# A change to a kernel

A Trainium2 kernel in raw Bass. Each change is traced through the code before it is run; then its result is given, and at the end why.

## The inputs

From the reference program:

~~~python
kernel_name = 'mk_hybrid_d1_jaxref_r8_0cd0e3'
~~~

The reference program's inputs, by name, type and shape:

~~~text
L0_attn_a_x: float32 [4, 512, 128]
L0_attn_a_proj_w: float32 [2, 128, 512]
L0_attn_a_proj_b: float32 [2, 512]
L0_attn_a_reto_w: float32 [2, 128, 128]
L0_attn_a_reto_b: float32 [2, 128]
L0_attn_a_ln1_g: float32 [2, 128]
L0_attn_a_ln1_b: float32 [2, 128]
L0_attn_a_ln2_g: float32 [2, 128]
L0_attn_a_ln2_b: float32 [2, 128]
L0_attn_a_ffn1_w: float32 [2, 128, 512]
L0_attn_a_ffn1_b: float32 [2, 512]
L0_attn_a_ffn2_w: float32 [2, 512, 128]
L0_attn_a_ffn2_b: float32 [2, 128]
L0_attn_a_lnf_g: float32 [128]
L0_attn_a_lnf_b: float32 [128]
L0_attn_b_Wq: float32 [16, 128, 8]
L0_attn_b_Wk: float32 [16, 128, 8]
L0_attn_b_Wv: float32 [16, 128, 8]
L0_attn_b_Wo: float32 [128, 128]
L0_attn_b_bo: float32 [128]
L0_ffn_gate_w: float32 [128, 8]
L0_ffn_w1: float32 [8, 128, 512]
L0_ffn_w3: float32 [8, 128, 512]
L0_ffn_w2: float32 [8, 512, 128]
~~~

## The kernel

This version passes the check below. Parts that the changes do not touch are left out, as marked.

~~~python
from contextlib import ExitStack
import numpy as np
import concourse.bass as bass
from concourse import mybir
ALU = mybir.AluOpType
ACT = mybir.ActivationFunctionType
F32 = mybir.dt.float32
BF16 = mybir.dt.bfloat16
F16 = mybir.dt.float16
I32 = mybir.dt.int32
AX_X = mybir.AxisListType.X
P = 128
D = 128
NT = 16
SEQ = 4
TPS = NT // SEQ
L = TPS * P
LAYERS = 2
H = 16
HD = D // H
# ... lines 21 to 28 left out
NP3 = 3
KQ = NP3 * NP3 * HD
# ... lines 31 to 44 left out
PICKS = 2
NTL = PICKS * NT + E - 1
# ... lines 47 to 58 left out
def constants():
# ... lines 60 to 75 left out
    c[:, C_TOK:C_TOK + NT] = FIRST + PICKS * (P * np.arange(NT)[None, :] + i[:, None])
# ... lines 77 to 90 left out
def stat_plan():
# ... lines 92 to 101 left out
    return {key: b for b, key in enumerate(plan)}
# ... lines 103 to 117 left out
def ring_plan():
# ... lines 119 to 145 left out
    return {key: k for k, key in enumerate(plan)}
# ... lines 147 to 165 left out
def pair_plan():
    plan = LEAD_USES + [use for s in range(SEQ) for v in range(NV) for use in slot_uses(s, v)] + LAST_USES
    return {key: k for k, key in enumerate(plan)}
# ... lines 169 to 174 left out
def mixer_kernel(nc, a_x, a_const, a_decay, a_proj_w, a_proj_bc, a_proj_bq, a_kv_b, a_reto_w, a_reto_b, a_lng, a_lnb,
                 a_lnf, a_ffn1_w, a_ffn1_b, a_ffn2_w, a_ffn2_b, a_wqkv, a_wo, a_bo,
                 a_gate_w, a_w1, a_w3, a_w2, a_out):
    with ExitStack() as ctx:
# ... lines 179 to 182 left out
        def sem(name):
            return ctx.enter_context(nc.semaphore(name))
# ... lines 185 to 206 left out
        w2b = tuple(w.rearrange("p (f n) -> p f n", f=FB)
                    for w in (ffn_w[:, 0, 0, :], ffn_w[:, 0, 1, :], ffn_w[:, 1, 1, :]))
        xb = proj_w[:, :, :].rearrange("p l n -> p (l n)")[:, 0:XB * XROW].rearrange(
            "p (b c) -> p b c", b=XB)
        x16 = kv_b[:, :, :].rearrange("p l n -> p (l n)")[:, 0:2 * D].bitcast(F16).rearrange(
            "p (b c) -> p b c", b=2)
        X = sb("X", [P, NT, D])
        R = sb("R", [P, NT, D])
        xn = sb("xn", [P, NT, D])
        xT = sb("xT", [P, 2, L])
        str_ = sb("str_", [P, TPS, 6])
        mvr = sb("mvr", [P, 2, TPS, 2])
        nrm = sb("nrm", [P, 2, 4, TPS])
        st6 = sb("st6", [P, 2 * TPS, 6])
        mv = sb("mv", [P, 2 * TPS, 2])
        rs = sb("rs", [P, 3, 2 * TPS])
        pm = sb("pm", [P, 4, 8 * P])
        pt = pm[:, :, :].rearrange("p b (k n) -> p b k n", k=2)
        pmf = pm[:, :, :].rearrange("p b n -> p (b n)")
        eT = pmf[:, 0:2 * F].rearrange("p (a f n) -> p a f n", a=2, f=FB)
# ... lines 227 to 234 stand in the diff
            "p (j b g a x) -> p j b g a x", j=TPS, b=2, g=2, a=NG)
        work = va[:, :, :, :].rearrange("p j a x -> p (j a x)")
        sxT = work[:, 0:2 * L].rearrange("p (a n) -> p a n", a=2)
        qgT = work[:, 2 * L:4 * L].rearrange("p (a n) -> p a n", a=2)
        vp = work[:, 4 * L:4 * L + 2 * NG * 40 * HG].rearrange("p (b a x) -> p b a x", b=2, a=NG)
        xrow1 = work[:, 4 * L:4 * L + NT * XROW].rearrange("p (t c) -> p t c", t=NT)
        ysb = work[:, 4 * L + NT * XROW:4 * L + NT * XROW + YB * D].rearrange("p (b n) -> p b n", b=YB)
        qkf = sb("qkf", [P, 2, L])
        qkt_att = R[:, 0:2 * TPS, :].rearrange("p (a i) n -> p a (i n)", a=2)
        qkp = sb("qkp", [P, NP3, 2, L], BF16)
        qst = sb("qst", [P, 2, H * L], BF16)
        kst = sb("kst", [P, 2, H * L], BF16)
        qx = kst[:, 1, :].bitcast(F32).rearrange("p (b j n) -> p b j n", b=2, j=HG)
        kf = qkp[:, :, :, :].rearrange("p i q n -> p (i q n)").bitcast(F32)[:, 0:2 * L].rearrange(
            "p (b n) -> p b n", b=2)
        hT = qst[:, 1, :].bitcast(F32).rearrange("p (a f n) -> p a f n", a=2, f=FB)
        raw = tuple(stack[:, 0, :].bitcast(F32) for stack in (qst, kst))
        stage = tuple(raw[2 * e // E][:, e % (E // 2) * 2 * F:(e % (E // 2) + 1) * 2 * F] for e in range(E))
        all_sums = wall32[:, 0:2 * F]
        xrow0 = raw[0][:, 0:NT * XROW].rearrange("p (t c) -> p t c", t=NT)
        vs = sb("vs", [P, 2, TPS * D])
        fills = vs[0:KS - KQ, 0, :]
# ... lines 257 to 271 left out
        mxT = late[0:NP3 * HG, 3 * L:3 * L + L // 2].bitcast(BF16)
        mxf = late[:, 3 * L + L // 2:3 * L + L // 2 + TPS * NP3 * HG].rearrange("p (i w) -> p i w", i=TPS)
# ... lines 274 to 277 left out
        scratch = tuple(R[:, c * TPS:(c + 1) * TPS, :].rearrange("p k n -> p (k n)") for c in (0, 2))
# ... lines 279 to 286 left out
        sl = sb("sl", [P, PICKS, TPS])
        idx = sb("idx", [P, NT, PICKS], I32)
        e2 = sb("e2", [P, 2, TPS])
        w12 = sb("w12", [P, NT, PICKS])
        slot_ = [x[:, 0:TPS * E].rearrange("p (k e) -> p k e", k=TPS) for x in scratch]
        hit_ = [x[:, TPS * E:TPS * E * (1 + PICKS)].rearrange("p (r k e) -> p r k e", r=PICKS, k=TPS)
                for x in scratch]
        tail = late[:, L:2 * L]
        after = tail[:, 0:NTL * E].rearrange("p (t e) -> p t e", e=E)
# ... lines 296 to 315 left out
        mxb = sb("mxb", [P, TPS, NP3, HG], BF16)
# ... lines 317 to 319 left out
        parts_dram = nc.dram_tensor("parts_dram", (2, 2, 5, P, L), BF16, kind="Internal").ap()
        rows_dram = nc.dram_tensor("rows_dram", (SPARE + P, XROW), F32, kind="Internal").ap()
        outs_dram = nc.dram_tensor("outs_dram", (FIRST + 2 * PICKS * ROWS, D), F32, kind="Internal").ap()
# ... lines 323 to 356 left out
        idf_sb = sem("idf_sb")
        y_out = [sem(f"y_out{b}") for b in range(YB)]
        yk_in = [sem(f"yk_in{b}") for b in range(4)]
        out_done = sem("out_done")
        filled = sem("filled")
        stack_fill = sem("stack_fill")
        parts_out = sem("parts_out")
        st_in = [[sem(f"st_in{b}_{g}") for g in range(NG)] for b in range(2)]
        st_zero = (sem("st_zeroa"), sem("st_zerob"))
        max_in = sem("max_in")
        v_chain = sem("v_chain")
        p_chain = sem("p_chain")
        xn_ready = sem("xn_ready")
        first_sb = sem("first_sb")
        stats_sb = sem("stats_sb")
        nrm_sb = sem("nrm_sb")
        xn_act = sem("xn_act")
        ring_ps = sem("ring_ps")
        ring_sb = (sem("ring_sba"), sem("ring_sbb"))
        pair_ps = sem("pair_ps")
# ... lines 377 to 382 stand in the diff
        kv_sb = sem("kv_sb")
        vp_sb = sem("vp_sb")
        kg_sb = sem("kg_sb")
        sc_ps = sem("sc_ps")
        pm_sb = sem("pm_sb")
        re_ps = sem("re_ps")
        rg_sb = sem("rg_sb")
        dst_sb = sem("dst_sb")
        state_sb = sem("state_sb")
        ro_ps = sem("ro_ps")
        ro_up = sem("ro_up")
        reto_added = sem("reto_added")
        ffn2_added = sem("ffn2_added")
        bo_added = sem("bo_added")
        shift_sb = sem("shift_sb")
        lg_d = sem("lg_d")
        routed = sem("routed")
        va_zero = sem("va_zero")
        lg_e = sem("lg_e")
        w_hi = sem("w_hi")
        w_lo = sem("w_lo")
# ... lines 404 to 408 left out
        m2_up = sem("m2_up")
# ... lines 410 to 418 left out
        A = LAYERS * SEQ
        def wait_ring(eng, *key):
            eng.wait_ge(freed(*key), RING[key] // 2 + 1)
        def freed(*key):
            return ring_sb[RING[key] % 2]
        def wait_pair(eng, *key):
            eng.wait_ge(pair_sb[PAIR[key] % 2], PAIR[key] // 2 + 1)
# ... lines 426 to 435 left out
        def wait_front(eng, what, c):
            if c >= A + 2:
                wait_pair(eng, what, c - A)
            else:
                wait_ring(eng, *front_key(what, c))
        @block.sync
        def _(sp):
            x_t = a_x.rearrange("(t p) d -> p t d", p=P)
            sp.dma_start(X[:, 0:TPS, :], x_t[:, 0:TPS, :]).then_inc(in_x[0], 16)
            sp.dma_start(lng[:, :], a_lng).then_inc(in_ret, 16)
            sp.dma_start(lnb[:, :], a_lnb).then_inc(in_ret, 16)
            sp.dma_start(proj_bc[:, :, :], a_proj_bc.rearrange("p (l c) -> p l c", l=LAYERS)).then_inc(in_ret, 16)
            sp.dma_start(proj_bq[:, :, :], a_proj_bq.rearrange("p (l j) -> p l j", l=LAYERS)).then_inc(in_ret, 16)
            sp.dma_start(proj_w[:, :, :], a_proj_w.rearrange("l d n -> d l n")).then_inc(in_ret, 16)
            sp.dma_start(kv_b[:, :, :], a_kv_b.partition_broadcast(P)).then_inc(in_ret, 16)
            for s in (2, 3):
                sp.dma_start(X[:, TPS * s:TPS * s + TPS, :], x_t[:, TPS * s:TPS * s + TPS, :]).then_inc(in_x[s], 16)
            sp.dma_start(reto_w[:, :, :], a_reto_w.rearrange("l d n -> d l n")).then_inc(in_reto, 16)
            sp.dma_start(reto_b[:, :, :], a_reto_b.partition_broadcast(P)).then_inc(in_reto, 16)
            sp.dma_start(lnf[:, :, :], a_lnf.partition_broadcast(P)).then_inc(in_ffn, 16)
            sp.dma_start(ffn1_w, a_ffn1_w.rearrange("l d n -> d l n")).then_inc(in_ffn, 16)
            sp.dma_start(ffn1_b[:, :, :], a_ffn1_b.rearrange("p (l f) -> p l f", l=LAYERS)).then_inc(in_ffn, 16)
            for layer in range(LAYERS):
                sp.dma_start(ffn2_w[:, layer, :, :],
                             a_ffn2_w[layer].rearrange("(f p) n -> p f n", p=P)).then_inc(in_ffn, 16)
            sp.dma_start(ffn2_b[:, :, :], a_ffn2_b.partition_broadcast(P)).then_inc(in_ffn, 16)
            sp.dma_start(gate_w[:, :], a_gate_w).then_inc(in_ffn, 16)
# ... lines 463 to 475 stand in the diff
                sp.dma_start(parts_dram[b, :, 2].rearrange("q p n -> p q n"), qkp[:, 2, :, :]).then_inc(parts_out, 16)
                sp.wait_ge(parts_out, 4 * 16 * (s + 1))
# ... lines 478 to 486 stand in the diff
                        for stack, which, first in ((qst, 0, 0), (kst, 1, u)):
                            part = parts_dram[b, which, first:first + NP3].rearrange("i p n -> (i p) n")
                            part = part.rearrange("(k h) n -> k (h n)", h=H)
                            sp.dma_start(stack[r, b, o], part[:, o]).then_inc(st_in[b][g], 16)
            def largest_weights():
                sp.wait_ge(w_max, E)
                sp.dma_start(amax_dram, amax[:, :]).then_inc(amax_out, 16)
                sp.wait_ge(amax_out, 16)
                sp.dma_start(all_sums.rearrange("p (r e) -> p r e", e=E),
                             amax_dram.partition_broadcast(P)).then_inc(amax_in, 16)
            def pad_rows():
                sp.wait_ge(pad_sb, 2)
                sp.dma_start(rows_dram.rearrange("(b p) c -> p b c", p=P),
                             pad[:, :].unsqueeze(1).to_broadcast([P, SPARE // P + 1, XROW])).then_inc(pad_out, 16)
            def experts(m):
                def rows_in(n):
                    k = m * NTL + n
                    if k >= XB:
                        sp.wait_ge(xt_ps, k - XB + 1)
                        sp.wait_ge(ids_sb, k - XB + 1)
                    code = sp.value_load(codes[0:1, n:n + 1], min_val=0, max_val=E * SPARE + E - 1)
                    expert = sp.snap(code % E)
                    row = sp.snap(code // E)
                    sp.dma_start(xb[:, k % XB, :], rows_dram[bass.ds(row, P), :]).then_inc(x_in[k % XB], 16)
                    return expert
                def w2_load(n, e):
                    k = m * NTL + n
                    if k >= WB2:
                        sp.wait_ge(m2_ps, k - WB2 + 1)
                    sp.dma_start(w2b[k % WB2], a_w2[bass.ds(e, 1), :, :].rearrange("a (f p) d -> p (a f) d", p=P)
                                 ).then_inc(w2_in[k % WB2], 16)
                sp.wait_ge(tables, m + 1)
                sp.wait_ge(rows_out, 16 * PICKS * NT * (m + 1))
                expert = [rows_in(n) for n in range(AHEAD)]
                for n in range(NTL):
                    w2_load(n, expert[n])
                    if (m, n) == (0, 2):
                        sp.dma_start(bo[:, :], a_bo.partition_broadcast(P)).then_inc(in_att, 16)
                    if n + AHEAD < NTL:
                        expert.append(rows_in(n + AHEAD))
                for b in range(YB):
                    sp.wait_ge(y_out[b], 16 * len(range(b, (m + 1) * NTL, YB)))
# ... lines 529 to 537 stand in the diff
            sp.wait_ge(w_lo, E)
            sp.wait_ge(sc_ps, 2 * LAST)
            sp.wait_ge(stats_sb, STAT[(LNM1, SEQ - 1)] + 1)
            sp.dma_start(wqkv, a_wqkv.rearrange("c d n -> d c n")).then_inc(in_att, 16)
            sp.dma_start(wo, a_wo).then_inc(in_att, 16)
            experts(0)
            for s in range(SEQ):
                stacks(s)
            experts(1)
            o_t = a_out.rearrange("(t p) d -> p t d", p=P)
            for s in range(SEQ):
                sp.wait_ge(m2_up, SEQ + s + 1)
                sp.dma_start(o_t[:, TPS * s:TPS * s + TPS, :], X[:, TPS * s:TPS * s + TPS, :]).then_inc(out_done, 16)
            sp.wait_ge(out_done, 16 * SEQ)
        @block.gpsimd
        def _(pool):
            nc.gpsimd.memset(vp, 0.0).then_inc(filled, 1)
            pool.wait_ge(filled, 1)
            def constant_rows():
                nc.gpsimd.memset(fills, 0.0).then_inc(filled, 1)
                pool.wait_ge(filled, 2)
                nc.gpsimd.memset(ones[0:NP3, :], 1.0).then_inc(filled, 1)
            def part_rests(s):
                pool.wait_ge(q3_sb, s)
                wait_front(pool, "k", A + s)
                nc.gpsimd.tensor_tensor(qkt_att, qkf[:, :, :], qkp[:, 0, :, :], ALU.subtract).then_inc(qt_sb, 1)
                pool.wait_ge(q2_sb, s + 1)
                nc.gpsimd.tensor_tensor(qkp[:, 2, :, :], qkt_att, qkp[:, 1, :, :], ALU.subtract).then_inc(q3_sb, 1)
            def link(ins):
                p_chain_n[0] += 1
                ins.then_inc(p_chain, 1)
                pool.wait_ge(p_chain, p_chain_n[0])
# ... lines 570 to 591 left out
            def add_reto(c):
# ... lines 593 to 596 left out
                add_bias(R, c % SEQ, reto_b[:, c // SEQ, :]).then_inc(reto_added, 1)
            def add_ffn2(c):
                pool.wait_ge(xn_act, STAT[ln_up(c)] + 1)
                add_bias(R, c % SEQ, ffn2_b[:, c // SEQ, :]).then_inc(ffn2_added, 1)
            def add_bo(s):
                pool.wait_ge(in_att, in_att_n)
                pool.wait_ge(xn_act, STAT[(LNC, s)] + 1)
                add_bias(X, s, bo[:, :]).then_inc(bo_added, 1)
# ... lines 605 to 613 left out
            def add_shift(s):
                r = slice(TPS * s, TPS * s + TPS)
                pool.wait_ge(xn_ready, s + 1)
                nc.gpsimd.tensor_tensor(X[:, r, :], X[:, r, :], lnf[:, 1, :].unsqueeze(1).to_broadcast([P, TPS, D]),
                                        ALU.add).then_inc(shift_sb, 1)
            def scatter_rows(m, s):
# ... lines 620 to 625 left out
                for k in range(TPS):
                    t = TPS * s + k
                    for r in range(PICKS):
# ... lines 629 to 692 left out
        def _(dve):
            chain = [0]
            def link(ins):
                chain[0] += 1
                ins.then_inc(v_chain, 1)
                dve.wait_ge(v_chain, chain[0])
            def bc(ap, shape, axis):
                return ap.unsqueeze(axis).to_broadcast(shape)
            def first_sums(s):
                for k in range(TPS):
                    ins = nc.vector.bn_stats(st6[:, k, :], X[:, TPS * s + k, :])
# ... lines 704 to 707 left out
            def first_factors(s):
# ... lines 709 to 720 left out
                for out, o in ((xn, TPS), (R, 0)):
                    for k in range(TPS):
                        t = TPS * s + k
                        ins = nc.vector.tensor_scalar(out[:, t, :], X[:, t, :], mv[:, k, 0:1], y[:, o + k:o + k + 1],
                                                      ALU.subtract, ALU.mult)
                ins.then_inc(xn_ready, 1)
            def inverse_deviations(tiles):
                link(nc.vector.tensor_scalar(rs[:, 0, 0:tiles], mv[:, 0:tiles, 1], EPS, None, ALU.add))
                return inverse_roots(tiles)
            def inverse_roots(tiles):
                v, y, z = (rs[:, i, 0:tiles] for i in range(3))
# ... lines 732 to 754 left out
                if b >= 1:
                    dve.wait_ge(nrm_sb, b)
                if b >= 2:
                    dve.wait_ge(xn_act, b - 1)
                v, y = (nrm[:, b % 2, k, :] for k in range(2))
                link(nc.vector.tensor_scalar(v, mvr[:, b % 2, :, 1], EPS, None, ALU.add))
                link(nc.vector.tensor_scalar(y.bitcast(I32), v.bitcast(I32), -0.5, float(0x5f3759df),
                                             ALU.mult, ALU.add))
            def better_guess(b):
                v, y, z = (nrm[:, b % 2, k, :] for k in range(3))
                link(nc.vector.tensor_tensor(z, y, y, ALU.mult))
                link(nc.vector.scalar_tensor_tensor(out=z, in0=z, scalar=-0.5, in1=v, op0=ALU.mult, op1=ALU.mult))
                link(nc.vector.scalar_tensor_tensor(out=y, in0=z, scalar=1.5, in1=y, op0=ALU.add, op1=ALU.mult))
            def factor_times_mean(b):
                y, w = nrm[:, b % 2, 1, :], nrm[:, b % 2, 3, :]
                nc.vector.scalar_tensor_tensor(out=w, in0=y, scalar=-1.0, in1=mvr[:, b % 2, :, 0], op0=ALU.mult,
                                               op1=ALU.mult).then_inc(nrm_sb, 1)
            def row_sums(src, s):
                for k in range(TPS):
                    ins = nc.vector.bn_stats(st6[:, TPS + k, :], src[:, TPS * s + k, :])
                link(ins)
# ... lines 776 to 785 stand in the diff
                link(nc.vector.tensor_scalar(amax[:, :], amax[:, :], 1e-30, None, ALU.max))
                link(nc.vector.tensor_scalar(wexp[:, :].bitcast(I32), amax[:, :].bitcast(I32), 0x7f800000, None,
                                             ALU.bitwise_and))
                nc.vector.tensor_scalar(wscale[:, :].bitcast(I32), wexp[:, :].bitcast(I32), -1.0,
                                        float(268 << 23), ALU.mult, ALU.add)
                nc.vector.tensor_scalar(winv[:, :].bitcast(I32), wexp[:, :].bitcast(I32), -float(26 << 23), None,
                                        ALU.add).then_inc(w_scaled, 1)
            def low_weight(e):
                dve.wait_ge(w_hi, e + 1)
                nc.vector.scalar_tensor_tensor(
                    out=wall[:, e, 1, :, :].rearrange("p w n -> p (w n)"), in0=stage[e],
                    scalar=wscale[:, e:e + 1], in1=wall[:, e, 0, :, :].rearrange("p w n -> p (w n)"),
                    op0=ALU.mult, op1=ALU.subtract).then_inc(w_lo, 1)
            def blocks():
                def keys_values(t):
                    dve.wait_ge(kv_ps, t + 1)
                    if t >= 2:
                        dve.wait_ge(re_ps, t - 1)
                        dve.wait_ge(kg_sb, t - 1)
                        dve.wait_ge(vp_sb, t - 1)
                    nc.vector.tensor_tensor(kvb[:, t % 2, :], PC[:, 0, 0:2 * D], kv_b[:, t // NT, :],
                                            ALU.add).then_inc(kv_sb, 1)
                def decay_q(c):
# ... lines 809 to 811 left out
                    nc.vector.tensor_tensor(
                        qgT[:, c % 2, :].rearrange("p (t n) -> p t n", t=TPS),
                        qkf[:, c % 2, :].rearrange("p (t n) -> p t n", t=TPS),
                        bc(const[:, C_GQ:C_GQ + P], [P, TPS, P], 1), ALU.mult).then_inc(qg_sb, 1)
                def decay_scores(t, u):
                    dve.wait_ge(sc_ps, 2 * t + u + 1)
                    src = PA if u == 0 else PB
                    nc.vector.tensor_tensor(pm[:, 2 * (t % 2) + u, :],
# ... lines 820 to 847 left out
                def add_out(t):
# ... lines 849 to 851 left out
                    nc.vector.tensor_tensor(R[:, r, :], PC[:, 0, 2 * D:3 * D], R[:, r, :], ALU.add).then_inc(ro_up, 1)
                def sums(t):
                    dve.wait_ge(ro_up, t + 1)
                    ins = nc.vector.bn_stats(str_[:, t % TPS, :], R[:, t % NT, :])
# ... lines 856 to 864 left out
                for t in range(LAST + 2):
# ... lines 866 to 890 left out
                    if u == 0 and 3 <= n < SEQ + 3:
                        row_sums(R, n - 3)
# ... lines 893 to 912 left out
            def add_ffn(c):
# ... lines 914 to 917 left out
                nc.vector.tensor_tensor(R[:, r, :], ring_bank[k % 2][:, :].rearrange("p (k n) -> p k n", k=TPS),
                                        R[:, r, :], ALU.add).then_inc(freed("down", c), 1)
                wait_ring(dve, "down", c)
            def leave_sums(*seqs):
                for i, s in enumerate(seqs):
                    for k in range(TPS):
                        ins = nc.vector.bn_stats(st6[:, TPS * i + k, :], R[:, TPS * s + k, :])
# ... lines 925 to 929 left out
            def leave_rows(*seqs):
                y = rs[:, 1, :]
                for i, s in enumerate(seqs):
                    for k in range(TPS):
                        t = TPS * s + k
                        ins = nc.vector.scalar_tensor_tensor(
                            out=xn[:, t, :], in0=R[:, t, :], scalar=mv[:, TPS * i + k, 0:1], in1=lnf[:, 0, :],
                            op0=ALU.subtract, op1=ALU.mult)
                link(ins)
                dve.wait_ge(shift_sb, seqs[-1] + 1)
                for i, s in enumerate(seqs):
                    for k in range(TPS):
                        t = TPS * s + k
                        ins = nc.vector.scalar_tensor_tensor(
                            out=X[:, t, :], in0=xn[:, t, :], scalar=y[:, TPS * i + k:TPS * i + k + 1],
                            in1=X[:, t, :], op0=ALU.mult, op1=ALU.add)
                link(ins)
                for i, s in enumerate(seqs):
                    for k in range(TPS):
                        ins = nc.vector.bn_stats(st6[:, TPS * i + k, :], X[:, TPS * s + k, :])
# ... lines 950 to 996 left out
            def less_largest(m, s):
# ... lines 998 to 1002 left out
                nc.vector.tensor_tensor(lgd[:, :, :] if m == 1 else all_exps[:, s, :, :], lg[:, :, :], bc(lgm[:, :], [P, TPS, E], 2),
                                        ALU.subtract).then_inc(lg_d, 1)
# ... lines 1005 to 1013 left out
            def ranks(m, s):
# ... lines 1015 to 1020 left out
                nc.vector.tensor_scalar(taken[:, c % 2, :].rearrange("p (k e) -> p k e", k=TPS), ranks_of(m, s),
                                        float(PICKS), None, ALU.is_lt).then_inc(routed, 1)
# ... lines 1023 to 1029 left out
            def all_shares():
# ... lines 1031 to 1036 left out
                link(nc.vector.reciprocal(w12[:, :, 0], total))
                nc.vector.tensor_tensor(w12[:, :, 1], w12[:, :, 0], second, ALU.mult)
            def pick_shares(m, s):
# ... lines 1040 to 1049 left out
                link(nc.vector.reciprocal(w12[:, r, 0], e2[:, 1, :]))
                nc.vector.tensor_tensor(w12[:, r, 1], w12[:, r, 0], e2[:, 0, :], ALU.mult)
            def pick_slots(m, s):
# ... lines 1053 to 1057 left out
                if s == 0:
                    link(nc.vector.tensor_copy(base[:, 0, :], const[:, C_EOFF:C_EOFF + E]))
                    nc.vector.tensor_scalar(xrow_[m][:, :, D + 1:XROW],
                                            const[:, C_TOK:C_TOK + NT].unsqueeze(2), float(m * PICKS * ROWS), None,
# ... lines 1062 to 1068 left out
                for i in range(PICKS):
# ... lines 1070 to 1075 left out
            def low_rows(m, s):
# ... lines 1077 to 1079 left out
                nc.vector.scalar_tensor_tensor(out=parts_[m][:, r, 1, :], in0=xn[:, r, :], scalar=XSCALE,
                                               in1=parts_[m][:, r, 0, :], op0=ALU.mult,
                                               op1=ALU.subtract)
            def tile_tables(m):
                if m == 1:
                    dve.wait_ge(m1_ps, NTL)
                link(nc.vector.tensor_tensor(cex, base[:, (m * SEQ + SEQ) % 2, :], const[:, C_EOFF:C_EOFF + E],
                                             ALU.subtract))
# ... lines 1088 to 1098 left out
                link(nc.vector.tensor_tensor(tb, iota, tb, ALU.subtract))
# ... lines 1100 to 1107 left out
            def experts(m):
# ... lines 1109 to 1122 left out
                        dve.wait_ge(m1_si, k - 1)
                        dve.wait_ge(m1_sb, k - 1)
                    nc.vector.tensor_copy(invb[:, k % 2:k % 2 + 1], winv[:, bass.ds(e, 1)])
                    nc.vector.tensor_copy(
                        wbuf[:, k % 2, :, :, :].rearrange("p i w n -> p (i w n)").unsqueeze(1),
                        wall[:, bass.ds(e, 1), :, :, :].rearrange("p a i w n -> p a (i w n)")).then_inc(wb_sb, 1)
                def hidden(k):
                    dve.wait_ge(m1_si, k + 1)
                    dve.wait_ge(m1_ps, k + 1)
                    if k >= 2:
                        dve.wait_ge(m2_ps, k - 1)
                    nc.vector.scalar_tensor_tensor(
                        out=eT[:, k % 2, :, :].rearrange("p f n -> p (f n)"), in0=PB[:, k % 2, :],
                        scalar=invb[:, k % 2:k % 2 + 1], in1=silu_a[:, k % 2, :], op0=ALU.mult,
                        op1=ALU.mult).then_inc(m1_sb, 1)
                def expert_out(n):
                    k = m * NTL + n
                    if k >= YB:
                        dve.wait_ge(y_out[k % YB], 16 * (k // YB))
                    dve.wait_ge(m2_ps, k + 1)
# ... lines 1143 to 1157 stand in the diff
                    if m == 0 and s < 2:
                        row_sums(X, s)
                        means(LNC, s)
                        mean_factors(STAT[(LNC, s)])
                if m == 0:
                    leave_and_route()
                    routing_tables()
                else:
                    route(m, SEQ - 1)
                    choose_slots(m, SEQ - 1)
                tile_tables(m)
                if m == 0:
                    all_shares()
                expert_weights(0, expert_of(0))
                e = expert_of(1)
                for n in range(NTL):
                    if n + 1 < NTL:
                        expert_weights(n + 1, e)
                    if n + 2 < NTL:
                        e = expert_of(n + 2)
# ... lines 1178 to 1186 left out
            def attention():
                def spread_values(s, b):
                    wait_front(dve, "v", A + s)
# ... lines 1190 to 1202 left out
                def minus_max(g):
# ... lines 1204 to 1208 left out
                    link(nc.vector.scalar_tensor_tensor(out=mxr[:, :, :], in0=rmax[:, :, :], scalar=-1.0,
                                                        in1=mxb[:, :, 0, :], op0=ALU.mult, op1=ALU.subtract))
                    link(nc.vector.tensor_copy(mxb[:, :, 1, :], mxr[:, :, :]))
                    link(nc.vector.tensor_tensor(mxb[:, :, 2, :], mxr[:, :, :], mxb[:, :, 1, :], ALU.subtract))
                    nc.vector.tensor_copy(mxf.rearrange("p i (w h) -> p i w h", w=NP3),
# ... lines 1214 to 1227 left out
                def add_out(s):
# ... lines 1229 to 1232 left out
                    nc.vector.tensor_tensor(X[:, r, :], PA[:, n % 2, :].rearrange("p (i n) -> p i n", i=TPS),
                                            X[:, r, :], ALU.add).then_inc(pair_sb[n % 2], 1)
                def out_sums(s):
                    wait_pair(dve, "wo", s)
                    row_sums(X, s)
# ... lines 1238 to 1250 left out
                for s in range(SEQ):
                    for v in range(NV):
# ... lines 1253 to 1257 left out
                        if s == 0 and v in (3, 11):
                            row_sums(X, 2 + v // GV)
# ... lines 1260 to 1300 left out
        def _(act):
            def ring(*key):
                act.wait_ge(ring_ps, RING[key] + 1)
                return ring_bank[RING[key] % 2][:, :]
            def turn(n, s, src):
                dst_ = xT[:, xt_buffer(n, s), :]
                if n in (LNM1, LNC, LNM2):
                    return nc.scalar.activation(dst_, src, ACT.Copy)
                return nc.scalar.activation(dst_, src, ACT.Identity, bias=lnb[:, n - 1:n], scale=lng[:, n - 1:n])
            def queries(c, src):
                if c >= 2:
                    act.wait_ge(sc_ps, 2 * TPS * (c - 1))
                    act.wait_ge(qg_sb, c - 1)
                for j in range(HG):
                    nc.scalar.activation(qx[:, c % 2, j, :], src, ACT.Identity, bias=proj_bq[:, c // SEQ, j:j + 1],
                                         scale=const[:, C_QM + j:C_QM + j + 1])
                return nc.scalar.activation(qkf[:, c % 2, :], src, ACT.Identity, bias=proj_bc[:, c // SEQ, 0:1])
            def keys(c, src):
                return nc.scalar.activation(kf[:, c % 2, :], src, ACT.Identity, bias=proj_bc[:, c // SEQ, 1:2])
            def first_part(s, which, src):
                if which == 0:
                    act.wait_ge(qg_sb, A)
                    if s >= 1:
                        act.wait_ge(parts_out, 4 * 16 * s)
                        act.wait_ge(qt_sb, s)
                for o in (qkf[:, which, :], qkp[:, 0, which, :]):
# ... lines 1327 to 1334 stand in the diff
                q, k = (queries, keys) if c < A else (lambda c, src: first_part(c - A, 0, src),
                                                      lambda c, src: first_part(c - A, 1, src))
                q(c, ring("q", c)).then_inc(freed("q", c), 1)
# ... lines 1338 to 1343 stand in the diff
                if s >= 2:
                    act.wait_ge(va_sb, s - 1)
                else:
                    act.wait_ge(stack_fill, 4 * 16)
                return nc.scalar.activation(vs[:, s % 2, :], src, ACT.Copy)
            def plain_turn(n, s):
                turn(n, s, ring("turn", n, s)).then_inc(freed("turn", n, s), 1)
            def logits(m, s):
                plain_turn((LNM1, LNM2)[m], s)
                keep_logits(m, s).then_inc(freed("router", m, s), 1)
            def keep_logits(m, s, src=None):
                c = m * SEQ + s
                if src is None:
                    src = ring("router", m, s)
                if c >= 1:
                    act.wait_ge(routed, c)
                return nc.scalar.activation(lg[:, :, :].rearrange("p k e -> p (k e)"), src[:, 0:TPS * E], ACT.Copy)
            def exp_all():
                act.wait_ge(lg_d, SEQ)
                e = all_exps.rearrange("p s k e -> p (s k e)")
# ... lines 1364 to 1367 left out
            def keep_counts(m, s, src=None):
# ... lines 1369 to 1372 left out
                return nc.scalar.activation(cnt_[m], src[:, 0:(TPS + 1) * E], ACT.Copy)
            def high_rows(m, s):
                r = slice(TPS * s, TPS * s + TPS)
                act.wait_ge(xn_act, STAT[((LNM1, LNM2)[m], s)] + 1)
                if m == 1:
                    act.wait_ge(rows_out, 16 * PICKS * NT)
                else:
                    act.wait_ge(w_lo, E)
                nc.scalar.activation(parts_[m][:, r, 0, :], xn[:, r, :], ACT.Copy, scale=XSCALE).then_inc(hi_sb, 1)
# ... lines 1382 to 1387 left out
            def high_weight(e):
# ... lines 1389 to 1391 left out
                nc.scalar.activation(wall[:, e, 0, :, :].rearrange("p w n -> p (w n)"), stage[e], ACT.Copy,
                                     scale=wscale[:, e:e + 1]).then_inc(w_hi, 1)
            def normalize(n, s):
                b = STAT[(n, s)]
                act.wait_ge(nrm_sb, b + 1)
                src = X if n in (LNM1, LNC, LNM2) else R
# ... lines 1398 to 1402 left out
            def first_rows(s):
                act.wait_ge(first_sb, s)
                for out, o in ((xn, TPS), (R, 0)):
                    for k in range(TPS):
                        t = TPS * s + k
                        ins = nc.scalar.activation(out[:, t, :], X[:, t, :], ACT.Identity,
# ... lines 1409 to 1458 left out
            def stack_constants(i):
                stack, fill = ((qst, zeros), (kst, ones))[i % 2]
                if i == 0:
                    act.wait_ge(filled, 3)
                    act.wait_ge(rows_out, 16 * PICKS * NT)
                    act.wait_ge(w_lo, E)
                act.dma_start(stack[KQ:KS, i // 2, :].rearrange("r (h n) -> r h n", h=H),
                              fill.unsqueeze(1).to_broadcast([KS - KQ, H, L])).then_inc(stack_fill, 16)
            def experts(m):
                def tile_turned(k):
# ... lines 1469 to 1471 left out
                    nc.scalar.activation(x16[:, k % 2, :], ring_bank[k % 2][:, 0:D].bitcast(F16),
                                         ACT.Copy).then_inc(xt_sb, 1)
# ... lines 1474 to 1489 left out
                    keep_counts(0, 2).then_inc(freed("count", 0, 2), 1)
                    normalize(LNM1, 3)
                    logits(0, 3)
                    high_rows(0, 3)
                    keep_counts(0, 3).then_inc(freed("count", 0, 3), 1)
                    exp_all()
                else:
                    normalize(LNM2, SEQ - 1)
                    logits(m, SEQ - 1)
                    exp_logits(m, SEQ - 1)
                    high_rows(m, SEQ - 1)
                    keep_counts(m, SEQ - 1).then_inc(freed("count", m, SEQ - 1), 1)
                tile_turned(m * NTL)
                for k in range(m * NTL, (m + 1) * NTL):
                    if k + 1 < (m + 1) * NTL:
                        tile_turned(k + 1)
                    gate(k)
                    if m == 0 and k % 4 == 2 and k // 4 < 4:
                        stack_constants(k // 4)
                if m == 0:
# ... lines 1510 to 1516 stand in the diff
                        what, s = use[:2]
                        if what in ("max", "tr", "wo"):
                            continue
                        n = PAIR[use]
                        act.wait_ge(pair_ps, n + 1)
                        src = PA[:, n % 2, :]
                        if what == "mx":
                            if s >= 1:
                                act.wait_ge(max_in, 16 * s)
                            ins = nc.scalar.activation(mxT, src[0:NP3 * HG, :], ACT.Copy)
                        if what == "turn":
                            ins = turn(LNC, s, src)
                        if what == "mt":
                            ins = turn(LNM2, s, src)
                        if what == "rt":
                            ins = keep_logits(1, s, src)
                        if what == "ct":
                            ins = keep_counts(1, s, src)
                        if what == "q":
                            ins = first_part(s, 0, src)
# ... lines 1537 to 1540 left out
                        if what == "ao":
                            ins = nc.scalar.activation(aoT, src, ACT.Copy)
# ... lines 1543 to 1545 left out
                def maxima(g):
# ... lines 1547 to 1549 left out
                    act.dma_start(qst[KQ:KQ + NP3, b, o:o + HG * L], mxT).then_inc(max_in, 16)
                def weighted_out(s, b):
# ... lines 1552 to 1554 left out
                    nc.scalar.activation(aor[:, b, :], (P6, P7)[b][:, :], ACT.Copy).then_inc(ao_raw, 1)
# ... lines 1556 to 1565 left out
                act.wait_ge(m2_up, SEQ)
                for s in range(SEQ):
                    for v in range(NV):
# ... lines 1569 to 1574 left out
                        if v == NV - 2 and s + 2 < SEQ:
                            second_part(s + 2)
# ... lines 1577 to 1587 left out
            act.dma_start(X[:, TPS:2 * TPS, :], x_t[:, TPS:2 * TPS, :]).then_inc(in_x[1], 16)
# ... lines 1589 to 1597 left out
        def _(pe):
            mm = nc.tensor.matmul
            def ring(*key):
                k = RING[key]
# ... lines 1602 to 1604 left out
            def pair(*key):
                n = PAIR[key]
# ... lines 1607 to 1619 left out
            def channels(c, what, bank):
                wait_front(pe, "turn", c)
                col = "qk".index(what)
                w = proj_w[:, c // SEQ, col * D:(col + 1) * D] if c < A else wqkv[:, col, :]
                return mm(bank, w, xT[:, xt_buffer(*front_key("turn", c)[1:]), :], start=True, stop=True)
            def token_values(s, bank):
                wait_front(pe, "turn", A + s)
# ... lines 1627 to 1634 left out
            def queries_keys(c):
                channels(c, "q", ring("q", c)).then_inc(ring_ps, 1)
                channels(c, "k", ring("k", c)).then_inc(ring_ps, 1)
                if c >= A:
                    token_values(c - A, ring("v", c - A)).then_inc(ring_ps, 1)
# ... lines 1640 to 1666 left out
            def blocks():
# ... lines 1668 to 1692 left out
                def retain(t):
# ... lines 1694 to 1707 left out
                    for k, a in ((k, a) for k in range(HG) for a in range(NG)):
                        h = HG * a + k
                        ins = mm(PC[32 * a:32 * a + 32, 1, 0:P], vp[:, t % 2, a, 32 * k:32 * k + 32],
                                 pm[:, 2 * (t % 2) + h // 8, (h % 8) * P:(h % 8 + 1) * P],
# ... lines 1712 to 1772 left out
            def experts(m):
# ... lines 1774 to 1782 left out
                def up(k):
                    pe.wait_ge(xt_sb, k + 1)
                    pe.wait_ge(wb_sb, k + 1)
                    for w, (bank, read, done) in enumerate(((PA, m1_si, m1a_ps), (PB, m1_sb, m1_ps))):
                        if k >= 2:
                            pe.wait_ge(read, k - 1)
                        for f in range(FB):
                            for i, (part, x) in enumerate(((0, 0), (0, 1), (1, 0))):
                                ins = mm(bank[:, k % 2, f * P:(f + 1) * P], wbuf[:, k % 2, part, w, f * P:(f + 1) * P],
# ... lines 1792 to 1822 left out
                if m == 0:
                    pe.wait_ge(in_att, in_att_n)
                    front(A)
                    front(A + 1)
            def attention():
                def head(h, c, o, n):
                    return slice(h * L + o, h * L + o + n)
                def max_scores(g, n):
# ... lines 1831 to 1833 left out
                    pe.wait_ge(st_zero[s % 2], 16 * (s // 2 + 1))
# ... lines 1835 to 1838 left out
                    mm(bank[:, 0:w], qst[0:KS, s % 2, o + i * P:o + w], kst[0:KS, s % 2, o:o + w],
                       start=False, stop=True, skip_group_check=True).then_inc(pair_ps, 1)
                def turn_max(g):
                    bank = pair("mx", g)
                    pe.wait_ge(mx_sb, g + 1)
                    for i in range(TPS):
                        ins = nc.tensor.transpose(bank[0:NP3 * HG, i * P:(i + 1) * P], mxf[:, i, :], ident)
                    ins.then_inc(pair_ps, 1)
                def exp_scores(s, v):
# ... lines 1848 to 1857 left out
                    for k in range(2):
                        o = (2 * p + k) * L + j * P
                        ins = mm(bank[:, k, 0:w], kst[0:KS, s % 2, o:o + P], qst[0:KS, s % 2, o:o + w],
# ... lines 1861 to 1898 left out
                def run(uses):
                    for what, *key in uses:
                        if what == "max":
                            max_scores(*key)
                        if what == "mx":
                            turn_max(*key)
                        if what == "tr":
                            turn_weighted(*key)
                        if what == "ao":
                            turn_out(*key)
                        if what == "wo":
                            project(*key)
                        if what == "turn":
                            turns(LNC, key[0], pair("turn", *key)).then_inc(pair_ps, 1)
                        if what == "mt":
                            turns(LNM2, key[0], pair("mt", *key)).then_inc(pair_ps, 1)
                        if what == "rt":
                            wait_pair(pe, "mt", *key)
                            router(1, key[0], pair("rt", *key)).then_inc(pair_ps, 1)
                        if what == "ct":
                            count(1, key[0], pair("ct", *key)).then_inc(pair_ps, 1)
                        if what in "qk":
                            channels(A + key[0], what, pair(what, *key)).then_inc(pair_ps, 1)
                        if what == "v":
                            token_values(key[0], pair("v", *key)).then_inc(pair_ps, 1)
                pe.wait_ge(att_const, 1)
                pe.wait_ge(stack_fill, 4 * 16)
# ... lines 1926 to 1997 left out
~~~

## The check

Each version is built for the chip and then run in the instruction-level simulator with its race detector on. The run must end, and the outputs must be finite and agree with the reference within bounds. A version can fail by a data race, a semaphore race, a deadlock, NaN or inf, wrong values, a read of memory that it has not written, or a refusal by the build. The simulator fills memory that was never written with NaN and refuses most reads of bytes that still belong to an earlier tile.

## Change 1, to the kernel above

~~~diff
--- before.py
+++ after.py
@@ -227,8 +227,8 @@
         wbuf = pmf[:, 2 * F:6 * F].bitcast(F16).rearrange("p (a i w n) -> p a i w n", a=2, i=2, w=2)
         yk = (R[:, 2 * TPS:4 * TPS, :].rearrange("p (k r) n -> p k r n", r=PICKS),
               pm[:, 3, :].rearrange("p (k r n) -> p k r n", k=TPS, r=PICKS),
-              pm[:, 1, :].rearrange("p (k r n) -> p k r n", k=TPS, r=PICKS),
-              pm[:, 2, :].rearrange("p (k r n) -> p k r n", k=TPS, r=PICKS))
+              R[:, 0:2 * TPS, :].rearrange("p (k r) n -> p k r n", r=PICKS),
+              pm[:, 1, :].rearrange("p (k r n) -> p k r n", k=TPS, r=PICKS))
         VA = 9 * HD * HG
         va = sb("va", [P, TPS, NG, VA])
         vq = va[:, :, :, :].rearrange("p j a x -> p (j a x)")[:, 0:TPS * H * 32].rearrange(
@@ -377,6 +377,9 @@
         pair_sb = (sem("pair_sba"), sem("pair_sbb"))
         qt_sb = sem("qt_sb")
         q2_sb = sem("q2_sb")
+        yk_half = sem("yk_half")
+        qt_half = sem("qt_half")
+        q2_half = sem("q2_half")
         q3_sb = sem("q3_sb")
         qg_sb = sem("qg_sb")
         kv_ps = sem("kv_ps")
@@ -463,13 +466,23 @@
             for e in range(E):
                 sp.dma_start(stage[e][:, 0:F], a_w1[e]).then_inc(stage_in[e], 16)
                 sp.dma_start(stage[e][:, F:2 * F], a_w3[e]).then_inc(stage_in[e], 16)
+            def zero_row(s):
+                b = s % 2
+                sp.dma_start(qst[KQ:KQ + NP3, b, :], qst[KQ + 8:KQ + 8 + NP3, b, :]).then_inc(st_zero[b], 16)
             def stacks(s):
                 b = s % 2
-                sp.wait_ge(q2_sb, s + 1)
+                if s == 0:
+                    sp.wait_ge(stack_fill, 4 * 16)
+                    zero_row(0)
+                    sp.wait_ge(q2_half, 1)
+                else:
+                    sp.wait_ge(q2_sb, s + 1)
                 if s >= 2:
                     for g in range(NG):
                         sp.wait_ge(st_in[b][g], 6 * 16 * (s // 2))
                 for first, which in ((0, 0), (0, 1), (NP3, 1)):
+                    if s == 0 and which == 1:
+                        sp.wait_ge(q2_sb, 1)
                     sp.dma_start(parts_dram[b, which, first:first + 2].rearrange("i p n -> p i n"),
                                  qkp[:, 0:2, which, :]).then_inc(parts_out, 16)
                 sp.wait_ge(q3_sb, s + 1)
@@ -478,9 +491,8 @@
                 for g in range(NG):
                     if s >= 1:
                         sp.wait_ge(ex_ps, NV * (s - 1) + GV * g + PACE)
-                    if g == 0:
-                        sp.dma_start(qst[KQ:KQ + NP3, b, :],
-                                     qst[KQ + 8:KQ + 8 + NP3, b, :]).then_inc(st_zero[b], 16)
+                    if s >= 1 and g == 0:
+                        zero_row(s)
                     o = slice(g * HG * L, (g + 1) * HG * L)
                     for u in range(NP3):
                         r = slice(NP3 * HD * u, NP3 * HD * (u + 1))
@@ -529,9 +541,16 @@
                 rows = outs_dram[FIRST + m * PICKS * ROWS:FIRST + (m + 1) * PICKS * ROWS, :].rearrange(
                     "(s k p r) n -> s p k r n", s=SEQ, k=TPS, r=PICKS)
                 for s in range(SEQ):
+                    b = s % 2 if m == 0 else s
+                    if m == 0 and s >= 2:
+                        sp.wait_ge(m2_up, s - 1)
                     if m == 1 and s == 0:
                         sp.wait_ge(m2_up, SEQ)
-                    sp.dma_start(yk[s], rows[s]).then_inc(yk_in[s], 16)
+                    if (m, s) == (0, 0):
+                        sp.dma_start(yk[b][:, 0:TPS // 2], rows[s, :, 0:TPS // 2]).then_inc(yk_half, 16)
+                        sp.dma_start(yk[b][:, TPS // 2:TPS], rows[s, :, TPS // 2:TPS]).then_inc(yk_in[b], 16)
+                    else:
+                        sp.dma_start(yk[b], rows[s]).then_inc(yk_in[b], 16)
             largest_weights()
             pad_rows()
             sp.wait_ge(w_hi, E)
@@ -776,10 +795,15 @@
             def means(n, s):
                 mean_variance(STAT[(n, s)], st6[:, TPS:2 * TPS, :])
             def first_rests():
-                wait_front(dve, "k", A)
-                nc.vector.tensor_tensor(qkt_att, qkf[:, :, :], qkp[:, 0, :, :], ALU.subtract).then_inc(qt_sb, 1)
+                for which, key, rest in ((0, "q", qt_half), (1, "k", qt_sb)):
+                    wait_front(dve, key, A)
+                    nc.vector.tensor_tensor(qkt_att[:, which, :], qkf[:, which, :], qkp[:, 0, which, :],
+                                            ALU.subtract).then_inc(rest, 1)
+                dve.wait_ge(q2_half, 1)
+                nc.vector.tensor_tensor(qkp[:, 2, 0, :], qkt_att[:, 0, :], qkp[:, 1, 0, :], ALU.subtract)
                 dve.wait_ge(q2_sb, 1)
-                nc.vector.tensor_tensor(qkp[:, 2, :, :], qkt_att, qkp[:, 1, :, :], ALU.subtract).then_inc(q3_sb, 1)
+                nc.vector.tensor_tensor(qkp[:, 2, 1, :], qkt_att[:, 1, :], qkp[:, 1, 1, :],
+                                        ALU.subtract).then_inc(q3_sb, 1)
             def weight_scales():
                 dve.wait_ge(amax_in, 16)
                 link(nc.vector.tensor_reduce(amax[:, :], all_sums.rearrange("p (r e) -> p e r", e=E), AX_X, ALU.max))
@@ -1143,15 +1167,21 @@
                     nc.vector.tensor_copy(ysb[:, k % YB, :], PC[:, k % 2, 0:D]).then_inc(y_sb, 1)
                 def combine(s):
                     c = m * SEQ + s
-                    dve.wait_ge(yk_in[s], 16 * (m + 1))
-                    for r in range(PICKS):
-                        for k in range(TPS):
-                            t = TPS * s + k
-                            ins = nc.vector.scalar_tensor_tensor(
-                                out=X[:, t, :], in0=yk[s][:, k, r, :], scalar=w12[:, t, r:r + 1],
-                                in1=X[:, t, :], op0=ALU.mult, op1=ALU.add)
-                        if r + 1 < PICKS:
-                            link(ins)
+                    b = s % 2 if m == 0 else s
+                    tiles = [range(TPS // 2), range(TPS // 2, TPS)] if c == 0 else [range(TPS)]
+                    for part in tiles:
+                        if c == 0 and part[0] == 0:
+                            dve.wait_ge(yk_half, 16)
+                        else:
+                            dve.wait_ge(yk_in[b], 16 * (s // 2 + 1 if m == 0 else (3 if s < 2 else 1)))
+                        for r in range(PICKS):
+                            for k in part:
+                                t = TPS * s + k
+                                ins = nc.vector.scalar_tensor_tensor(
+                                    out=X[:, t, :], in0=yk[b][:, k, r, :], scalar=w12[:, t, r:r + 1],
+                                    in1=X[:, t, :], op0=ALU.mult, op1=ALU.add)
+                            if r + 1 < PICKS:
+                                link(ins)
                     ins.then_inc(m2_up, 1)
                     if m == 0:
                         dve.wait_ge(m2_up, c + 1)
@@ -1327,8 +1357,14 @@
                     ins = nc.scalar.activation(o, src, ACT.Copy)
                 return ins
             def second_part(s):
-                act.wait_ge(qt_sb, s + 1)
-                nc.scalar.activation(qkp[:, 1, :, :], qkt_att, ACT.Copy).then_inc(q2_sb, 1)
+                if s == 0:
+                    act.wait_ge(qt_half, 1)
+                    nc.scalar.activation(qkp[:, 1, 0, :], qkt_att[:, 0, :], ACT.Copy).then_inc(q2_half, 1)
+                    act.wait_ge(qt_sb, 1)
+                    nc.scalar.activation(qkp[:, 1, 1, :], qkt_att[:, 1, :], ACT.Copy).then_inc(q2_sb, 1)
+                else:
+                    act.wait_ge(qt_sb, s + 1)
+                    nc.scalar.activation(qkp[:, 1, :, :], qkt_att, ACT.Copy).then_inc(q2_sb, 1)
             def turn_queries_keys(c):
                 key = front_key("turn", c)
                 turn(key[1], key[2], ring(*key)).then_inc(freed(*key), 1)
@@ -1338,6 +1374,8 @@
                 k(c, ring("k", c)).then_inc(freed("k", c), 1)
             def front(c):
                 turn_queries_keys(c)
+                if c == A:
+                    second_part(0)
                 if c >= A:
                     values(c - A, ring("v", c - A)).then_inc(freed("v", c - A), 1)
             def values(s, src):
@@ -1510,7 +1548,8 @@
                     for s in range(2):
                         normalize(LNC, s)
                         front(A + s)
-                        second_part(s)
+                        if s >= 1:
+                            second_part(s)
             def attention():
                 def run(uses):
                     for use in uses:
~~~

### Trace

1. Hunks in order.
- `yk`: entries 2 and 3 become `R[:, 0:2 * TPS]` and `pm[:, 1]`; entries 0 and 1 stay `R[:, 8:16]` and `pm[:, 3]`.
- Semaphores `yk_half`, `qt_half`, `q2_half` are new.
- SP `stacks`: `zero_row(0)` moves ahead, behind `stack_fill`. The q DMA waits on `q2_half`, the k DMAs on `q2_sb`.
- SP result loads: layer 0 uses buffers `s % 2` with `m2_up` waits. The first load is split in halves.
- DVE `first_rests`: split into q and k halves.
- DVE `combine`: new buffer index, new counts, and a split for c == 0.
- ACT `second_part(0)`: split, and moved into `front(A)` ahead of `values`.

2. Sizes. `hidden` writes `eT[:, k % 2]`, FB*P wide, from `PB[:, k % 2, :]`, and `src = PA[:, n % 2, :]` is L = 512 wide. With F = 512, `eT` is pm row 0, and `wbuf` covers floats 1024 to 3071, rows 1 and 2. Each `yk` view holds 4*2*128 = 1024 floats. Both 8 tiles of R and one pm row have exactly that.

3. Do yk loads hit live weights? In layer 0 only R[8:16] and pm row 3 are used, neither in `wbuf`. In layer 1 `yk[3]` is pm row 1, inside `wbuf`. SP first waits on every `y_out[b]` to its full count, which follows the last matmuls and hence the last `wbuf` reads. It is closed by `sp.wait_ge(y_out[b], 16 * len(range(b, (m + 1) * NTL, YB)))`.

4. Is R[0:8] free for `yk[2]` in layer 1? It carries `qkt_att`. Its last reader is the last `qkp[:, 2]` subtraction, which signals `q3_sb`. SP waits for `q3_sb` 4 in `stacks(3)`, before `experts(1)`. Routing scratch in R is used by DVE before the layer-1 tables, so the `y_out` chain comes after it.

5. Counts of `yk_in`.
- Layer 0: s=0 gives `yk_half` 16 and `yk_in[0]` 16. s=1 gives `yk_in[1]` 16, s=2 `yk_in[0]` 32, s=3 `yk_in[1]` 32.
- DVE waits there: 16*(s//2+1) = 16, 16, 32, 32.
- Layer 1: `yk_in[0]` and `yk_in[1]` reach 48, `yk_in[2]` and `yk_in[3]` reach 16. DVE waits 48, 48, 16, 16.
All agree.

6. Can two DMAs in flight on one `yk_in` semaphore fill a wait early? The Trainium skill's DMA page warns of this. The s=2 load waits `m2_up` 1, which DVE gives after combine(0) has passed `yk_in[0] >= 16`. The s=3 load waits for 2. The layer-1 loads wait for 4. The halves of the first load use separate semaphores. The same waits cover write-after-read: combine(0) has read `yk[0]` by then, both halves, since the increment is on the last DVE instruction of part two.

7. Buffers now live longer: does another engine write pm row 3 or R[8:16] before combine(2) and combine(3)? Attention in pm on ACT comes after `act.wait_ge(m2_up, SEQ)`. `first_rests` writes R[0:8] only. Layer-1 scratch in R[8:12] is DVE work that comes later in its own order. No printed line intrudes.

8. Split combine. Part one, tiles 0 and 1: r=0, link, r=1. Part two, tiles 2 and 3: wait `yk_in[0]`, r=0, link, r=1. Each r=1 reads an X tile written before the link. The parts touch different X tiles. The statistics come after `dve.wait_ge(m2_up, c + 1)`. Slices `rows[s, :, 0:2]` and `yk[b][:, 0:2]` are both [128, 2, 2, 128].

9. `first_rests`, q half. ACT writes `qkf[:, 0]` and then `qkp[:, 0, 0]`, and increments `freed("q", c)` on the last. DVE waits for that key and writes `qkt_att[:, 0]`, while ACT may be writing the k halves, which are disjoint bytes. `front_key` is left out; its result for "q" cannot be read, though the same helper serves "k". Earlier R[0:8] users were routing on DVE itself or earlier layer work.

10. Same-engine read-after-write: DVE reads `qkt_att[:, 0]` that it wrote. The VectorE page says the drain does not make this safe. `q2_half` is incremented by ACT after it waited `qt_half`, which that write incremented, so the order exists. The k half goes likewise by `qt_sb` and `q2_sb`. `q3_sb` sits on the second subtraction; the first precedes it in the strict-FIFO DVE queue with a wait between them, and finishes before it.

11. ACT second part: `qkp[:, 1, 0]` overlies old `kf` bytes. The retention readers of `kf` are PE instructions issued before the q channels of sequence A, whose ring result ACT has waited for. `qkp[2]` lies beyond `kf`, which takes 4L bf16 elements.

12. SP reading: `q2_half >= 1` covers parts 0 and 1 of q, since ACT made part 0 earlier and the `qt_half` round trip stands between. The k DMAs wait `q2_sb`. Four `parts_out` increments of 16 remain per sequence, matching `4 * 16 * (s + 1)`. ACT in `first_part(1, 0)` waits `parts_out` 64 and `qt_sb` 1 before overwriting; the q rest is older than the k rest in DVE order.

13. Does `zero_row(0)` run too early? It needs the constant rows, and `sp.wait_ge(stack_fill, 4 * 16)` is the full count of four DMAs. Those were issued at k = 2, 6, 10, 14 of layer 0, and NTL is at least 32. PE still waits `st_zero[0]` 16, then 32 for s=2. Later s keep `zero_row(s)` at g == 0 behind `ex_ps`. The max rows come only after PE's work on that buffer.

14. Does moving `second_part(0)` ahead of `values` deadlock? ACT now releases v only after DVE has done both rests. DVE needs q and k of A, released before. PE needs the bank for v, freed by q or k. The danger is a DVE wait for v before `first_rests`; the printed v wait is in `spread_values`, local to `attention`. The call site of `first_rests` is left out. Its other waits had to be met already before `normalize(LNC, 1)`, as the old `second_part(0)` stood there too.

15. SP cycle: SP waits `m2_up` 1 and 2 before `stacks(0)`. DVE's combine(0) and combine(1) need only loads already issued. ACT needs `parts_out` 64 at `front(A + 1)`, after `second_part(0)`, so SP is served. combine(2) needs only the load issued after `m2_up` 1. No cycle is visible.

16. Forecast: no fault found in the printed lines. The riskiest new access is the reload of `yk[0]` for s=2, closed by `sp.wait_ge(m2_up, s - 1)`. Remaining doubt is the unseen place of `first_rests` against a DVE wait for v, and the unseen `front_key`. A pass is expected.

Verdict before the run: it passes the check (chance of passing: 87 in 100).

### Result

The version passed the check.

## Why change 1 passed

A near version failed with a data race:

~~~text
RaceCondition: Single-core race (core 0)
READ(qst) without proper synchronization with prior op WRITE(qst) that updates stack_fill to 16, but this READ only waited on stack_fill >= 0. Both are SDMA packets (numbered per (queue, engine) ring, over the whole run, in the order their producers registered them): prior is packets on HWDGE queue of Activation (qActDynamicHW) engines 0,1,2,3,4,5,6,7,8,9,10,11 (#3 on engine 0); current is packets on HWDGE queue of SP (qSPDynamicHW) engines 0,1,2 (#123 on engine 0): different DMA queues, and nothing but a waited semaphore orders packets across queues. Remedy: wait the earlier DMA's semaphore b [cut]
[cut]
~~~

From that version to this one:

~~~diff
--- before.py
+++ after.py
@@ -473,4 +473,5 @@
                 b = s % 2
                 if s == 0:
+                    sp.wait_ge(stack_fill, 4 * 16)
                     zero_row(0)
                     sp.wait_ge(q2_half, 1)
~~~

The easiest place to break was the fill of the constant rows in `qst`. ACT's four DMAs in `stack_constants` write rows `KQ:KS` and raise `stack_fill`. `zero_row(0)` reads rows `KQ + 8:KQ + 8 + NP3` of `qst` on SP's queue.

Before the change, that read stood after SP's `q2_sb` and `q3_sb` waits. On ACT, `front(A)` ran `values` with `act.wait_ge(stack_fill, 4 * 16)` before `second_part(0)`, so `q2_sb` implied that the fills had landed. The change removes this in two ways: `zero_row(0)` comes first, and `second_part(0)` now precedes `values`.

The added `sp.wait_ge(stack_fill, 4 * 16)` replaces the lost order. 64 is the full count of four DMAs. The near version lacks only that line, and its message names SP's READ of `qst` against ACT's fill with `stack_fill >= 0`. The rule is in the message and the DMA skill page: only a waited completion semaphore orders two DMAs on different queues.

The shared `yk` buffers hold as well. The s = 2 load waits for `m2_up` 1 and the s = 3 load for 2. `yk_in[0]` and `yk_in[1]` go 16, 32, 48, one load at a time. The first load's halves have separate semaphores, and layer 1's `pm[:, 1, :]` is loaded after all `y_out` waits.

On a chip. No chip run of this version is shown, and a pass in the simulator leaves that open.

The trace in hindsight. The forecast was right. Step 13 decided it: it asked whether `zero_row(0)` is early and closed that with the full `stack_fill` count. It did not say what had protected the read before, namely the wait in `values` ahead of `second_part(0)`; step 14 saw the reordering only as a deadlock question. Steps 9 and 14 rested on left-out lines (`front_key`, the call site of `first_rests`), step 11 on unseen readers of `kf`, and step 7 on printed lines alone. The pass settles the doubts about a deadlock and about `front_key` for the simulated run.

To carry over. When a DMA is moved earlier, or a producer is moved ahead of another call on its engine, list which completion waits the old order implied, including those inside helpers such as `values`, and check that each one still needed is waited for, explicitly or by what another wait implies.
